# A change to a kernel

A Trainium2 kernel in raw Bass. Each change is traced through the code before it is run; then its result is given, and at the end why.

## The inputs

The reference program's inputs, by name, type and shape:

~~~text
x: float32 [8, 256, 512]
cond_2048: float32 [8, 512]
L0_cond_Wq: float32 [256, 256]
L0_cond_Wk: float32 [256, 256]
L0_cond_Wv: float32 [256, 256]
L0_cond_b: float32 [1]
L0_ffn_gate_W_packed: int32 [4096, 256]
L0_ffn_gate_scales: float32 [4096, 16]
L0_ffn_up_W_packed: int32 [4096, 256]
L0_ffn_up_scales: float32 [4096, 16]
L0_ffn_down_W_packed: int32 [512, 2048]
L0_ffn_down_scales: float32 [512, 128]
~~~

## The kernel

This version passes the check below. Parts that the changes do not touch are left out, as marked.

~~~python
from contextlib import ExitStack
import concourse.bass as bass
import numpy as np
from concourse import mybir
P = 128
B, C, T = 8, 256, 512
F = 4096
NHEAD, DH = 16, 16
CK = C // P
TT = T // P
BLOCK = 32
QUADS = NHEAD // 4
UNIT_HEADS = P // DH
HALF = 64
SLOTS = NHEAD // 2
SEED_ROW = 48
MAX_ROW = 51
STACK_ROWS = 53
SEED_Q = 1024.0
MASK_K = 32768.0
MAX_K = 16.0
SCORE_SCALE = DH ** -0.5
Y_SCALE = 64.0
W_SCALE = 64.0
I_SCALE = 64.0
CODE_SCALE = 2.0 ** 6
UNITS = F // P
GROUP = 4
CHUNKS = B * C // 512
STEPS = CHUNKS * UNITS
RING = 2 * GROUP
IN_RING = GROUP + 1
AHEAD_UNITS = 3
LAST_CHUNK = (CHUNKS - 1) * UNITS
LAST_SHARED = LAST_CHUNK // GROUP - 1
SOLO = 2
PAIRS = UNITS // 2
PAIR_RING = 3
BLOCKS = 7
A11, A12, A22, S3, S4, S1, S2 = range(BLOCKS)
B11, B21, B22, T1, T2, T3, T4 = range(BLOCKS)
PRODUCTS = ((A11, B11), (A12, B21), (S2, T2), (S1, T1), (S3, T3), (S4, B22), (A22, T4))
C11, C12, C21, C22 = range(4)
SUMS_AT, SUMS_TURN, SUMS_END = 30 * 8, 31, 94
HALVED = 4
WORDS = 2 * P + 2 * P + 256
DQ_STEPS = 3
STACK_DMAS = 10
MAX_DMAS = 2
def build(nc, x, mask, bias, wq, wk, wv, packed, scales, out):
    f32, f16, f8, u32 = mybir.dt.float32, mybir.dt.float16, mybir.dt.float8e4, mybir.dt.uint32
    ALU, ACT, AX = mybir.AluOpType, mybir.ActivationFunctionType, mybir.AxisListType
    ctx = ExitStack()
    with ctx:
        def sb(name, shape, dt):
            return ctx.enter_context(nc.sbuf_tensor(name, shape, dt))
        def ps(name, shape, dt):
            return ctx.enter_context(nc.psum_tensor(name, shape, dt))
        def sem(name):
            return ctx.enter_context(nc.semaphore(name))
# ... lines 61 to 72 left out
        f_dram = nc.dram_tensor("w_whole", [UNITS, P, 2, 512], f32, kind="Internal").ap()
        s_dram = nc.dram_tensor("w_sums", [PAIRS, P, 4, 2, 512], f16, kind="Internal").ap()
        w_dram = nc.dram_tensor("w_parts", [UNITS, P, 2, 2, WORDS], f16, kind="Internal").ap()
        big = sb("big", [P, 8192], f32)
        p_exp = big[:, :].rearrange("p (k e i q) -> p k e i q", k=TT, e=2, i=2)
        p_new = big[:, 0:2048].rearrange("p (n e q) -> p n e q", n=2, e=2)
        p_half = big[:, 2048:8192].bitcast(f16).rearrange("p (s c e i q) -> p s c e i q", s=3, c=2, e=2, i=2)
        pair_c = big[:, 0:4096].rearrange("p (r m n t) -> p r m n t", r=2, m=2, n=4)
        u2 = big[:, 4096:4608].rearrange("p (m t) -> p m t", m=2)
        pair_in = [big[:, 4608 + i * 1536:6144 + i * 1536].bitcast(f16).rearrange("p (r w) -> p r w", r=PAIR_RING)
                   for i in range(2)]
        acc = sb("acc", [P, 4, T], f32)
        stack = NHEAD * T
        wide = sb("wide", [P, 3 * stack], f16)
        q_stack = wide[:, 0:stack].rearrange("p (b s q) -> p b s q", b=2, q=T)
        k_stack = wide[:, stack:2 * stack].rearrange("p (b s q) -> p b s q", b=2, q=T)
        fast_w = [store[:, 0:BLOCKS * 1024].rearrange("p (n a w) -> p n a w", n=BLOCKS, a=2) for store in (
            dq[:, 0:BLOCKS * 512].bitcast(f16), wide[:, 0:BLOCKS * 1024], wide[:, BLOCKS * 1024:2 * BLOCKS * 1024])]
        v_words = TT * NHEAD * 32
        v_rows = wide[:, 2 * stack:2 * stack + 2 * v_words].bitcast(f32).rearrange(
            "p (u n d) -> p u n d", u=2, n=TT * UNIT_HEADS)
        v_half = wide[:, 2 * stack:2 * stack + 2 * v_words].rearrange(
            "p (u n c d) -> p u n c d", u=2, n=TT * UNIT_HEADS, c=2)
        parts = wide[:, 2 * stack + 2 * v_words:].rearrange("p (u n q) -> p u n q", u=2, q=T)
        qk = [[[parts[:, u, 2 * s + i, :] for i in range(2)] for u in range(2)] for s in range(2)]
# ... lines 98 to 101 left out
        gelu = sb("gelu", [P, 2, T], f32)
        inter = sb("inter", [P, T], f32)
# ... lines 104 to 129 left out
        any_dram = nc.dram_tensor("any_keys", [B, 1], f32, kind="Internal").ap()
        seed_dram = nc.dram_tensor("seed_rows", [B, 3, T], f16, kind="Internal").ap()
        qk_dram = nc.dram_tensor("qk_parts", [2, 4, DH, UNIT_HEADS, T], f16, kind="Internal").ap()
        psum = ps("psum", [P, 8, 512], f32)
        p_av, p_misc = psum[:, 6, :], psum[:, 7, :]
        def part_bank(n):
            return psum[:, n % 4, :]
        def score_bank(b, i):
            return 2 * i if b < SOLO else 0
        def out_bank(j, r):
            return psum[:, 2 + r % 2 if j < LAST_SHARED else 4 + r, :]
# ... lines 141 to 195 left out
        s_f_s = sem("s_f_s")
        s_hi_s = sem("s_hi_s")
        s_lo_s = sem("s_lo_s")
        s_out = sem("s_out")
        t_step = sem("t_step")
        fast_in = [sem(f"fast_in{i}") for i in range(PAIR_RING)]
        part_mm = sem("part_mm")
        part_kept = sem("part_kept")
        part_sum = sem("part_sum")
        pair_gelu = sem("pair_gelu")
        pair_inter = sem("pair_inter")
        pair_hi = sem("pair_hi")
        pair_lo = sem("pair_lo")
        gate_mm = sem("gate_mm")
        up_mm = sem("up_mm")
        gelu_s = sem("gelu_s")
        inter_s = sem("inter_s")
        in_hi_s = sem("in_hi_s")
        in_lo_s = sem("in_lo_s")
        sum_mm = sem("sum_mm")
# ... lines 216 to 220 left out
        AHEAD = 10
        PLAN = (
# ... lines 223 to 231 left out
        SHARED_PLAN = (
# ... lines 233 to 241 left out
        WORK = ("Q0", "K0", "Q1", "K1", "V0", "V1")
# ... lines 243 to 262 left out
        def of_batch(b, g):
            return (b, g) if g < 4 else (b + 1, g - 4)
        def of_side(side, g):
            return side if g < 4 else 1 - side
        def head_of(g, e, i):
            return 8 * (g // 2) + 4 * e + 2 * (g % 2) + i
        def v_at(g, e, i, k):
            h = head_of(g, e, i)
            return h // UNIT_HEADS, UNIT_HEADS * k + h % UNIT_HEADS
        def attention():
            for b in range(B):
                yield b, 0, "any", None
                for g in range(QUADS):
                    for step, arg in plan(g, b == 0, b == B - 1, b >= SOLO):
                        yield b, g, step, arg
            for step in "| A2 | A3 | AO | | Y | YN | |".split():
                yield B, 0, step, None
        def ffn(c):
            for u in range(UNITS * c, UNITS * (c + 1)):
                for step in ("G0", "G1", "G2", "G3", "U0", "U1", "U2", "U3"):
                    yield u, step, None
                if u >= GROUP and u % GROUP == 0:
                    for r in range(4):
                        for i in range(GROUP):
                            yield u, "D", (u // GROUP - 1, r, i)
        def last_chunk():
            late = []
            for r in range(PAIRS):
# ... lines 291 to 293 left out
                            yield r - 1, late.pop(0), None
                        yield r, "product", (n, m)
                    if (r, n) == (0, 1):
                        for row in range(4):
                            for i in range(GROUP):
                                yield r, "D", (LAST_SHARED, row, i)
                late = ["gelu", "inter", "halves"]
                if r % 2 == 0 and r > 0:
                    for row in range(4):
                        for i in range(GROUP):
                            if i == 1 and late:
                                yield r, late.pop(0), None
                            yield r, "D", (LAST_SHARED + r // 2, row, i)
            for step in late:
                yield PAIRS - 1, step, None
            for i in range(GROUP):
                for row in range(4):
                    yield PAIRS, "D", (STEPS // GROUP - 1, row, i)
        def schedule():
            steps = list(attention())
            ready = []
# ... lines 315 to 338 left out
        def wait_from(eng, sem, value):
            if not isinstance(value, int) or value > 0:
                eng.wait_ge(sem, value)
        def wait_apart(eng, spare, sem, value):
            eng.wait_ge(sem, value)
            eng.reg_mov(spare, 0)
        def half_slot(b, g, k):
            return (4 * (4 * (b - HALVED) + g) + k) % 3
        def v_slice(u):
            return v_half[:, u]
        def group_free(eng, n):
            wait_from(eng, sum_mm, 4 * (n // GROUP - 1))
        def pair(value):
            return float(np.array([value, value], np.float16).view(np.float32)[0])
        def load_x(sp, b):
            sp.dma_start(x_in, x[b].rearrange("(k p) t -> p k t", p=P)).then_inc(x_loaded, 16)
        def load_unit(sp, n):
            wait_from(sp, w_f_s, n - 1)
            sp.dma_start(dq_nibbles[:, n % 2, 1], packed[n]).then_inc(dq_in[n % 2], 16)
            sp.dma_start(dq_scales[:, n % 2],
                         scales[n].unsqueeze(1).broadcast_to([8, 16, WORDS])).then_inc(dq_in[n % 2], 16)
        def spill_unit(sp, n):
            sp.wait_ge(w_lo_s, n + 1)
            sp.dma_start(w_dram[n], w_ring[:, n % RING]).then_inc(w_out[n % RING], 16)
        def reload_unit(sp, n):
            group_free(sp, n)
            if n < UNITS + RING:
                sp.wait_ge(w_out[n % RING], 16 * (UNITS // RING))
            if n < LAST_CHUNK:
                sp.dma_start(w_ring[:, n % RING], w_dram[n % UNITS]).then_inc(w_in[n % RING], 16)
            else:
                sp.dma_start(w_ring[:, n % RING, :, :, 512:WORDS], w_dram[n % UNITS, :, :, :, 512:WORDS]).then_inc(
                    w_in[n % RING], 16)
        def spill_whole(sp, n):
            sp.wait_ge(w_f_s, n + 1)
            sp.dma_start(f_dram[n], dq_w[:, :, 0:512]).then_inc(f_out, 16)
        def load_pair(sp, p):
            if p == 0:
                sp.wait_ge(w_lo_s, UNITS)
            else:
                sp.wait_ge(s_lo_s, 2 * p)
            sp.wait_ge(f_out, 16 * UNITS)
            for i in range(2):
                for h in range(2):
                    sp.dma_start(pair_w[:, i, h].rearrange("p (e w) -> p e w", e=2),
                                 f_dram[2 * p + i, :, :, 256 * h:256 * h + 256]).then_inc(pair_w_in, 16)
        def spill_sums(sp, p, i):
            sp.wait_ge(s_lo_s, 2 * p + i + 1)
            sp.dma_start(s_dram[p, :, 2 * i:2 * i + 2], s_half[:, i]).then_inc(s_out, 16)
        def load_fast(sp, r):
            if r == 0:
                sp.wait_ge(s_f_s, 4 * PAIRS)
            elif r < PAIR_RING:
                sp.wait_ge(score_mm, 8 * 4 * B)
            else:
                sp.wait_ge(part_mm, len(PRODUCTS) * (r - PAIR_RING + 1))
            sp.wait_ge(s_out, 32 * PAIRS)
            slot = fast_w[r % PAIR_RING]
            for block, n, h in ((A11, 2 * r, 0), (A12, 2 * r, 1), (A22, 2 * r + 1, 1)):
                sp.dma_start(slot[:, block].rearrange("p a (e w) -> p (a e) w", e=2),
                             w_dram[n, :, :, :, 256 * h:256 * h + 256].rearrange("p a e w -> p (a e) w")).then_inc(
                                 fast_in[r % PAIR_RING], 16)
            sp.dma_start(slot[:, S3:BLOCKS], s_dram[r]).then_inc(fast_in[r % PAIR_RING], 16)
        def weight_sums(pool, p, n):
            even, odd = pair_w[:, 0], pair_w[:, 1]
            if n == 0:
                wait_apart(pool, pool_spare, pair_w_in, 64 * p + 64)
            else:
                wait_apart(pool, pool_spare, s_f_s, 4 * p + n)
            dst, a, b, op = ((even[:, 0], even[:, 0], odd[:, 0], ALU.subtract),
                             (s_sums[:, 1], odd[:, 1], even[:, 0], ALU.subtract),
                             (even[:, 1], even[:, 1], s_sums[:, 1], ALU.subtract),
                             (s_sums[:, 0], odd[:, 0], odd[:, 1], ALU.add))[n]
            nc.gpsimd.tensor_tensor(dst, a, b, op).then_inc(s_f_s, 1)
        def sums_of(i):
            return s_sums if i else pair_w[:, 0]
        def sums_hi(act, p, i):
            act.wait_ge(s_f_s, 4 * p + 4)
            wait_from(act, s_out, 32 * p)
            nc.scalar.activation(s_half[:, i, :, 0], sums_of(i), ACT.Copy, scale=CODE_SCALE * W_SCALE).then_inc(s_hi_s, 1)
        def sums_lo(dve, p, i):
            dve.wait_ge(s_hi_s, 2 * p + i + 1)
            nc.vector.scalar_tensor_tensor(out=s_half[:, i, :, 1], in0=sums_of(i), scalar=CODE_SCALE * W_SCALE,
                                           in1=s_half[:, i, :, 0], op0=ALU.mult, op1=ALU.subtract).then_inc(s_lo_s, 1)
        def quad_of(y, g):
            return y[:, :, g // 2 * P:g // 2 * P + P].rearrange(
                "p t (e l c) -> p t e l c", e=2, l=2)[:, :, :, g % 2, :]
        def sums_turn(u, step):
            at = 8 * u + 4 * (step[0] == "U") + int(step[1:]) - SUMS_AT if step != "D" else -1
            return divmod(at, SUMS_TURN) if 0 <= at < SUMS_TURN * (PAIRS + 1) and u < SUMS_END else (None, None)
        def store_rows(sp, c):
            for r in range(4):
                sp.wait_ge(acc_add, 4 * ((c + 1) * UNITS // GROUP - 1) + r + 1)
                sp.dma_start(out[(4 * c + r) * P:(4 * c + r + 1) * P, :], acc[:, r, :]).then_inc(stored, 16)
        def load_rows(sp, c):
            wait_from(sp, stored, 64 * c)
            sp.dma_start(acc[:, :, :], x.rearrange("b (k p) t -> p (b k) t", p=P)[:, 4 * c:4 * c + 4, :]).then_inc(acc_in, 16)
        def store_qk(sp, b, u, side):
            sp.wait_ge(qk_lo, 4 * b + 2 * u + side + 1)
            for n in (2 * side, 2 * side + 1):
                sp.dma_start(qk_dram[u, n].rearrange("r h q -> h r q"), parts[:, u, n]).then_inc(qk_out[u], 16)
# ... lines 440 to 450 left out
        def fill_stack(sp, b, side, u, again):
            sp.wait_ge(qk_out[u], 64 * b + 64)
            if again:
                sp.wait_ge(score_mm, 32 * (b - 2) + 16 * u + 16)
            for e in range(2):
                fill_half(sp, b, side, u, e)
        def move_max(sp, b, side, g):
            sp.wait_ge(max_lo_s, 4 * b + g + 1)
            for i in range(2):
                sp.dma_start(q_stack[MAX_ROW + i::HALF, side, 2 * g:2 * g + 2, :].rearrange(
                    "e h (t q) -> e (h t) q", q=P), max_rows[i][:, :]).then_inc(max_in, 16)
        def weight_f(pool, n):
            pool.wait_ge(dq_step, DQ_STEPS * n + DQ_STEPS)
            wait_from(pool, w_lo_s, n)
            wait_from(pool, f_out, 16 * n)
            nc.gpsimd.tensor_tensor(dq_w, dq_code.bitcast(f8),
                                    dq_scales[:, n % 2].unsqueeze(1).broadcast_to([P, 2, WORDS]),
                                    ALU.mult).then_inc(w_f_s, 1)
        def weight_hi(act, n):
            if n >= RING:
                group_free(act, n)
                act.wait_ge(w_out[n % RING], 16 * (n // RING))
            act.wait_ge(w_f_s, n + 1)
            nc.scalar.activation(w_ring[:, n % RING, 0], dq_w, ACT.Copy,
                                 scale=CODE_SCALE * W_SCALE).then_inc(w_hi_s, 1)
        def weight_lo(dve, n):
            dve.wait_ge(w_hi_s, n + 1)
            nc.vector.scalar_tensor_tensor(out=w_ring[:, n % RING, 1], in0=dq_w, scalar=CODE_SCALE * W_SCALE,
                                           in1=w_ring[:, n % RING, 0], op0=ALU.mult,
                                           op1=ALU.subtract).then_inc(w_lo_s, 1)
# ... lines 481 to 496 left out
        def _(sp):
# ... lines 498 to 522 left out
            for kind, b, g, step, arg in schedule():
                if kind == "ffn":
# ... lines 525 to 533 left out
                    elif step == "U0" and c and u % UNITS == 1:
                        store_rows(sp, c - 1)
                    elif step == "G2" and c and u % UNITS == 2:
                        load_rows(sp, c)
                    elif step == "U3" and u + AHEAD_UNITS < UNITS:
                        spill_whole(sp, u + AHEAD_UNITS)
                    elif step == "G1" and u == SUMS_END:
                        load_fast(sp, 0)
                    p, at = sums_turn(u, step)
                    if at == 8 and p < PAIRS:
                        load_pair(sp, p)
                    elif at == 1 and p > 0:
                        spill_sums(sp, p - 1, 0)
# ... lines 547 to 578 left out
        def _(pool):
# ... lines 580 to 590 left out
            def split_y(b, g):
                q = 4 * b + g
                if b >= 4:
                    pool.wait_ge(up_mm, UNITS * (b // 2 - 1))
                wait_apart(pool, pool_spare, y_norm, q + 1)
                if b == B - 1:
                    split_sums(q, g)
                    return
                hi, lo = (quad_of(y[:, :, b % 4 * C:b % 4 * C + C], g) for y in (y_hi, y_lo))
                f = y_f[:, :, :].rearrange("p t (e c) -> p t e c", e=2)
                nc.gpsimd.tensor_copy(hi, f).then_inc(y_hi_s, 1)
                wait_apart(pool, pool_spare, y_hi_s, q + 1)
                nc.gpsimd.tensor_tensor(lo, f, hi, ALU.subtract).then_inc(y_lo_s, 1)
            def split_sums(q, g):
# ... lines 605 to 621 left out
                wait_apart(pool, pool_spare, t_step, done + 8)
            def sums_low(g):
                t_hi, t_lo = (quad_of(part, g) for part in t_parts)
                wait_apart(pool, pool_spare, y_hi_s, 4 * (B - 1) + g + 1)
                nc.gpsimd.tensor_tensor(t_lo, t_f.rearrange("p n k (e c) -> p (n k) e c", e=2), t_hi,
                                        ALU.subtract).then_inc(y_lo_s, 1)
            def x_low(b):
                pool.wait_ge(x_hi_s, b + 1)
                nc.gpsimd.tensor_tensor(x_parts[1], x_in, x_parts[0],
                                        ALU.subtract).then_inc(x_lo_s, 1)
            def p_high(b, g, k, i):
                kk = 4 * (4 * b + g) + k
                pool.wait_ge(av_done, kk - 2)
                wait_apart(pool, pool_spare, exp_done, 2 * kk + i + 1)
                nc.gpsimd.tensor_copy(p_half[:, half_slot(b, g, k), 0, :, i], p_new[:, i]).then_inc(p_hi_s, 1)
            def clear_v(u):
                wait_apart(pool, pool_spare, av_done, 16 * (HALVED - 1) + 8 * u + 8)
                nc.gpsimd.memset(v_slice(u)[:, :, 0, DH:32], 0.0).then_inc(v_cleared, 1)
                wait_apart(pool, pool_spare, v_cleared, u + 1)
                nc.gpsimd.memset(v_slice(u)[:, :, 0, DH:DH + 1], 1.0 / Y_SCALE).then_inc(v_summed, 1)
            x_low(0)
            def inter_low(u):
                wait_apart(pool, pool_spare, in_hi_s, u + 1)
                nc.gpsimd.tensor_tensor(in_lo[:, u % IN_RING, :], inter[:, :], in_hi[:, u % IN_RING, :],
                                        ALU.subtract).then_inc(in_lo_s, 1)
            for kind, b, g, step, arg in schedule():
                if kind == "ffn":
# ... lines 649 to 652 left out
                        weight_f(pool, u + AHEAD_UNITS)
                    p, at = sums_turn(u, step)
                    if p != PAIRS and at in (18, 20, 22, 24):
                        weight_sums(pool, p, (at - 18) // 2)
                elif kind == "fast":
                    if (b, step, arg) == (0, "product", (1, 0)):
                        inter_low(LAST_CHUNK - 1)
                    elif step == "halves":
                        wait_apart(pool, pool_spare, pair_hi, b + 1)
                        nc.gpsimd.tensor_tensor(pair_in[1][:, b % PAIR_RING], pair_c[:, b % 2, 1].rearrange("p n t -> p (n t)"),
                                                pair_in[0][:, b % PAIR_RING], ALU.subtract).then_inc(pair_lo, 1)
                elif step == "YN":
                    split_y(*((b, g - 1) if g else (b - 1, 3)))
                    if b == B:
                        sums_low(3)
                elif step == "A0" and b == B - 1 and g:
                    sums_low(g - 1)
                elif step == "XH":
                    x_low(b + 1)
                elif step[0] == "S" and b >= HALVED:
                    p_high(b, g, int(step[1]), int(step[2]))
# ... lines 674 to 678 left out
        def _(act):
            def qk_part(b, side, u, first, bank):
                n = 4 * b + 2 * u + side
                if not first:
                    act.wait_ge(qk_out[u], 64 * b)
                    if side == 0 and u == 0:
                        act.wait_ge(any_set, b + 1)
                act.wait_ge(qk_proj, n + 1)
                scale = (1.0 if first else 1.0 / W_SCALE) if side else any_now[:, :]
                nc.scalar.activation(qk[side][u][0], bank, ACT.Copy, scale=scale).then_inc(qk_hi, 1)
# ... lines 689 to 699 left out
            def x_high(b):
                act.wait_ge(x_loaded, 16 * b + 16)
                wait_from(act, v_proj, 2 * b)
                nc.scalar.copy(x_parts[0], x_in).then_inc(x_hi_s, 1)
            def max_part(b, g, first):
                q = 4 * b + g
                act.wait_ge(max_t, q + 1)
                if not (first and g == 0):
                    act.wait_ge(max_in, 16 * MAX_DMAS * q)
                nc.scalar.activation(max_rows[0][:, :], p_misc[0:16, 0:P], ACT.Copy,
                                     scale=-1.0 / MAX_K).then_inc(max_hi_s, 1)
# ... lines 711 to 730 left out
            max_part(0, 0, True)
            def sums_high(g):
                act.wait_ge(t_step, 8 * g + 8)
                nc.scalar.copy(quad_of(t_parts[0], g), t_f.rearrange("p n k (e c) -> p (n k) e c", e=2)).then_inc(y_hi_s, 1)
            def copy_av(q):
                act.wait_ge(av_done, 4 * q + 4)
                wait_from(act, y_t, q)
                nc.scalar.copy(av_sb[:, :], p_av).then_inc(av_out, 1)
            def gelu_part(u):
                act.wait_ge(gate_mm, u + 1)
                wait_from(act, inter_s, u - 1)
                nc.scalar.activation(gelu[:, u % 2, :], psum[:, 2, :], ACT.Gelu_apprx_tanh,
                                     scale=1.0 / (Y_SCALE * W_SCALE)).then_inc(gelu_s, 1)
            def inter_high(u):
                act.wait_ge(inter_s, u + 1)
                if u >= IN_RING:
                    act.wait_ge(sum_mm, 4 * ((u - IN_RING) // GROUP + 1))
                nc.scalar.copy(in_hi[:, u % IN_RING, :], inter[:, :]).then_inc(in_hi_s, 1)
            for kind, b, g, step, arg in schedule():
                if kind == "ffn":
# ... lines 751 to 758 left out
                    if p != PAIRS and at in (28, 30):
                        sums_hi(act, p, (at - 28) // 2)
                    continue
                if kind == "fast":
                    c = pair_c[:, b % 2]
                    if (b, step, arg) == (0, "product", (0, 0)):
                        inter_high(LAST_CHUNK - 1)
                    elif step == "product" and arg == (0, 1):
                        act.wait_ge(part_mm, len(PRODUCTS) * b + 1)
                        wait_from(act, pair_lo, b - 1)
                        nc.scalar.copy(c[:, :, C22], part_bank(len(PRODUCTS) * b).rearrange(
                            "p (m t) -> p m t", m=2)).then_inc(part_kept, 1)
                    elif step == "gelu":
                        act.wait_ge(part_sum, len(PRODUCTS) * b + len(PRODUCTS))
                        nc.scalar.activation(c[:, 0], c[:, 0], ACT.Gelu_apprx_tanh,
                                             scale=1.0 / (Y_SCALE * W_SCALE)).then_inc(pair_gelu, 1)
                    elif step == "halves":
                        act.wait_ge(pair_inter, b + 1)
                        if b >= PAIR_RING:
                            act.wait_ge(sum_mm, 4 * (LAST_SHARED + 1 + (b - PAIR_RING) // 2 + 1))
                        nc.scalar.copy(pair_in[0][:, b % PAIR_RING], c[:, 1].rearrange("p n t -> p (n t)")).then_inc(pair_hi, 1)
                    continue
                q, first = 4 * b + g, b == 0
                if step[0] == "S":
                    k, i = int(step[1]), int(step[2])
                    act.wait_ge(score_mm, 8 * q + 2 * k + i + 1)
                    wait_from(act, av_done, 4 * q - 3 + k)
# ... lines 786 to 792 left out
                    nc.scalar.activation(p_exp[:, k, :, i], psum[:, bank:bank + 2, :], ACT.Exp,
                                         scale=SCORE_SCALE).then_inc(exp_done, 1)
                elif step == "AO":
                    copy_av(q - 1)
                elif step == "A0" and b == B - 1 and g:
                    sums_high(g - 1)
                elif step == "YN" and b == B:
                    sums_high(3)
                elif step == "MH":
                    max_part(*of_batch(b, g + 1), False)
                elif step == "MV":
                    nb, ng = of_batch(b, g + 1)
                    move_max(act, nb, of_side(b % 2, g + 1), ng)
                elif step[0:2] in WORK and step[2] == "h":
# ... lines 807 to 816 left out
        def _(dve):
# ... lines 818 to 823 left out
            nc.vector.reduce_max(any_b, mask_b, AX.X).then_inc(dve_own, 1)
            nc.vector.tensor_scalar(mask_s, mask_b, 1.0, MASK_K, ALU.subtract, ALU.mult).then_inc(dve_own, 1)
            nc.vector.tensor_scalar(bias_s, bias_b, 1.0 / (SCORE_SCALE * SEED_Q), None, ALU.mult).then_inc(dve_own, 1)
            dve.wait_ge(dve_own, 3)
            nc.vector.tensor_scalar(seed[:, 0, :], mask_s, any_b, None, ALU.mult).then_inc(dve_own, 1)
            nc.vector.tensor_scalar(bias_s, bias_s, any_b, None, ALU.mult).then_inc(dve_own, 1)
            dve.wait_ge(dve_own, 5)
            nc.vector.tensor_copy(bias_hi, bias_s).then_inc(dve_own, 1)
            dve.wait_ge(dve_own, 6)
            nc.vector.tensor_tensor(bias_lo, bias_s, bias_hi, ALU.subtract).then_inc(dve_own, 1)
            nc.vector.tensor_scalar(mask_s, mask_b, 0.0, None, ALU.mult).then_inc(dve_own, 1)
            dve.wait_ge(dve_own, 8)
            nc.vector.tensor_scalar(seed[:, 1, :], mask_s, bias_hi, None, ALU.add).then_inc(setup, 1)
            nc.vector.tensor_scalar(seed[:, 2, :], mask_s, bias_lo, None, ALU.add).then_inc(setup, 1)
            def qk_part(b, side, u, bank, first):
                n = 4 * b + 2 * u + side
                dve.wait_ge(qk_hi, n + 1)
                scale = (1.0 if first else 1.0 / W_SCALE) if side else any_now[:, :]
                nc.vector.scalar_tensor_tensor(out=qk[side][u][1], in0=bank, scalar=scale, in1=qk[side][u][0],
                                               op0=ALU.mult, op1=ALU.subtract).then_inc(qk_lo, 1)
            def reduce_maximum(b, g, n):
                q = 4 * b + g
                if n == 0:
                    wait_from(dve, max_t, q - 1)
                dve.wait_ge(max_mm, 16 * q + n + 1)
                column = 8 * (n % 2) + n // 2
                nc.vector.reduce_max(maxima[:, g % 2, column:column + 1], psum[:, 4 + n % 2, :], AX.X).then_inc(max_red, 1)
            def reduce_pair(b, g, n, bank):
                q = 4 * b + g
                if n == 0:
                    wait_from(dve, max_t, q - 1)
                dve.wait_ge(max_mm, 16 * q + n + 2)
                nc.vector.reduce_max(maxima[:, g % 2, n // 2:n // 2 + 9:8], psum[:, bank:bank + 2, :],
                                     AX.X).then_inc(max_red, 2)
            def max_part(b, g):
                q = 4 * b + g
                dve.wait_ge(max_hi_s, q + 1)
                nc.vector.scalar_tensor_tensor(out=max_rows[1][:, :], in0=p_misc[0:16, 0:P], scalar=-1.0 / MAX_K,
                                               in1=max_rows[0][:, :], op0=ALU.mult,
                                               op1=ALU.subtract).then_inc(max_lo_s, 1)
            def normalise(q):
                dve.wait_ge(y_t, q + 1)
                nc.vector.reciprocal(y_rec[:, :, :], y_rows[:, :, :, DH]).then_inc(y_rec_s, 1)
                dve.wait_ge(y_rec_s, q + 1)
                wait_from(dve, y_lo_s, q)
                nc.vector.tensor_tensor(y_f[:, :, :].rearrange("p k (h d) -> p k h d", h=4), y_rows[:, :, :, 0:DH],
                                        y_rec[:, :, :].unsqueeze(3).broadcast_to([P, TT, 4, DH]),
                                        ALU.mult).then_inc(y_norm, 1)
# ... lines 872 to 886 left out
            def inter_part(u):
                dve.wait_ge(gelu_s, u + 1)
                dve.wait_ge(up_mm, u + 1)
                wait_from(dve, in_lo_s, u)
                nc.vector.scalar_tensor_tensor(out=inter[:, :], in0=psum[:, 3, :],
                                               scalar=I_SCALE / (Y_SCALE * W_SCALE),
                                               in1=gelu[:, u % 2, :], op0=ALU.mult, op1=ALU.mult).then_inc(inter_s, 1)
            def add_rows(j, r):
                dve.wait_ge(sum_mm, 4 * j + r + 1)
                if j % (UNITS // GROUP) == 0:
                    dve.wait_ge(acc_in, 16 * (j // (UNITS // GROUP)) + 16)
                else:
                    dve.wait_ge(acc_add, 4 * (j - 1) + r + 1)
                nc.vector.scalar_tensor_tensor(out=acc[:, r, :], in0=out_bank(j, r), scalar=1.0 / (I_SCALE * W_SCALE),
                                               in1=acc[:, r, :], op0=ALU.mult, op1=ALU.add).then_inc(acc_add, 1)
            def sum_part(r, n):
                c, at = pair_c[:, r % 2], len(PRODUCTS) * r
                bank = part_bank(at + n).rearrange("p (m t) -> p m t", m=2)
                dve.wait_ge(part_mm, at + n + 1)
                if n == 1:
                    dve.wait_ge(part_kept, r + 1)
                else:
                    dve.wait_ge(part_sum, at + {2: 1, 3: 2, 4: 3, 5: 5, 6: 6}[n])
                if n == 2:
                    nc.vector.tensor_tensor(u2, bank, c[:, :, C22], ALU.add).then_inc(part_sum, 1)
                    return
                if n == 4:
                    nc.vector.tensor_tensor(c[:, :, C21], bank, u2, ALU.add).then_inc(part_sum, 1)
                dst, src = {1: (C11, C22), 3: (C12, None), 4: (C22, C12), 5: (C12, C12), 6: (C21, C21)}[n]
                nc.vector.tensor_tensor(c[:, :, dst], bank, u2 if src is None else c[:, :, src], ALU.add).then_inc(part_sum, 1)
            def p_low(b, g, k, i):
                kk = 4 * (4 * b + g) + k
                dve.wait_ge(p_hi_s, 2 * (kk - 16 * HALVED) + i + 1)
                dve.wait_ge(av_done, kk - 2)
                slot = p_half[:, half_slot(b, g, k), :, :, i]
                nc.vector.tensor_tensor(slot[:, 1], p_new[:, i], slot[:, 0], ALU.subtract).then_inc(p_lo_s, 1)
            def v_low(b, u):
                dve.wait_ge(v_hi_s, 2 * (b - HALVED) + u + 1)
                nc.vector.scalar_tensor_tensor(out=v_slice(u)[:, :, 1, 0:DH],
                                               in0=p_misc.rearrange("p (n d) -> p n d", d=DH),
                                               scalar=1.0 / W_SCALE, in1=v_slice(u)[:, :, 0, 0:DH],
                                               op0=ALU.mult, op1=ALU.subtract).then_inc(v_ready, 1)
            late = None
            for kind, b, g, step, arg in schedule():
# ... lines 931 to 947 left out
                elif kind == "fast":
                    if step == "D" and arg[2] == GROUP - 1:
                        add_rows(arg[0], arg[1])
                    elif step == "product" and arg[0] and arg[1]:
                        sum_part(b, arg[0])
                    elif step == "inter":
                        c = pair_c[:, b % 2]
                        dve.wait_ge(pair_gelu, b + 1)
                        nc.vector.scalar_tensor_tensor(out=c[:, 1], in0=c[:, 1], scalar=I_SCALE / (Y_SCALE * W_SCALE),
                                                       in1=c[:, 0], op0=ALU.mult, op1=ALU.mult).then_inc(pair_inter, 1)
                elif step == "any":
                    if b < B - 1:
                        nc.vector.tensor_copy(any_now[:, :], any_key[:, b + 1:b + 2]).then_inc(any_set, 1)
                elif step == "m":
                    if b < SOLO:
                        reduce_maximum(*of_batch(b, arg[0]), arg[1])
# ... lines 964 to 978 left out
        def _(pe):
            def first_qk(side, u, bank):
                for k in range(CK):
                    last = nc.tensor.matmul(bank, w_proj[side][:, k, u * P:(u + 1) * P], x_in[:, k, :],
                                            start=(k == 0), stop=(k == CK - 1))
                last.then_inc(qk_proj, 1)
            def first_v():
                for t in range(TT):
                    for k in range(CK):
                        last = nc.tensor.matmul(p_misc[:, t * P:(t + 1) * P], x_in[:, k, t * P:(t + 1) * P],
                                                w_proj[2][:, k, 0:P], start=(k == 0), stop=(k == CK - 1))
                last.then_inc(v_proj, 1)
            def project_qk(side, u, k):
                for n, (i, j) in enumerate(((0, 0), (0, 1), (1, 0))):
                    last = nc.tensor.matmul(p_misc, w_parts[side][i][:, k, u * P:(u + 1) * P], x_parts[j][:, k, :],
                                            start=(k == 0 and n == 0), stop=(k == CK - 1 and n == 2))
                if k == CK - 1:
                    last.then_inc(qk_proj, 1)
# ... lines 997 to 1005 left out
            def max_tile(b, side, g, n, bank):
                if n == 0:
                    pe.wait_ge(stack_in[g // 2], 16 * STACK_DMAS * b + 16 * STACK_DMAS)
                e, i, t = n % 2, n // 8, n // 2 % 4
                rows, s = slice(HALF * e, HALF * e + MAX_ROW), 2 * g + i
                nc.tensor.matmul(psum[:, bank + e, :], q_stack[rows, side, s, t * P:(t + 1) * P],
                                 k_stack[rows, side, s, :], start=True, stop=True).then_inc(max_mm, 1)
            def early_tile(g, n):
                if (g, n) == (0, 2):
                    pe.wait_ge(qk_lo, 4)
                if n % 2 == 0:
                    wait_from(pe, max_red, 16 * g + n - 2)
                max_tile(0, 0, g, n, 4 - n // 2 % 2 * 2)
            def lone_tile(b, side, g, n):
                pe.wait_ge(max_red, 16 * (4 * b + g) + n - 1)
                max_tile(b, side, g, n, 4)
            def tile_pair(b, side, g, n):
                pe.wait_ge(max_red, 16 * (4 * b + g) + n)
                max_tile(b, side, g, n, 4)
                max_tile(b, side, g, n + 1, 4)
            def transpose_maxima(b, g):
                pe.wait_ge(max_red, 16 * (4 * b + g) + 16)
                nc.tensor.transpose(p_misc[0:16, 0:P], maxima[:, g % 2, :], ident[:, :]).then_inc(max_t, 1)
# ... lines 1029 to 1068 left out
            def transpose_y(q):
                pe.wait_ge(av_out, q + 1)
                for t in range(TT):
                    last = nc.tensor.transpose(p_av[:, t * P:(t + 1) * P], av_sb[:, t * P:(t + 1) * P], ident[:, :])
                last.then_inc(y_t, 1)
# ... lines 1074 to 1087 left out
            def three_products(dst, u, m, k):
                w, c = w_ring[:, u % RING], u // UNITS % 2
                cols = slice((k // 2 * 2 + m) * P, (k // 2 * 2 + m) * P + P)
                hi, lo = (y[:, k, 512 * c:512 * c + 512] for y in (y_hi, y_lo))
                nc.tensor.matmul(dst, w[:, 0, k % 2, cols], hi, start=(k == 0), stop=False)
                nc.tensor.matmul(dst, w[:, 0, k % 2, cols], lo, start=False, stop=False)
                return nc.tensor.matmul(dst, w[:, 1, k % 2, cols], hi, start=False, stop=(k == TT - 1))
            def wait_bank(u, used, freed):
                if u > GROUP and u % GROUP == 1:
                    pe.wait_ge(acc_add, 4 * (u // GROUP - 1) + used + 3)
                else:
                    wait_from(pe, freed, u)
# ... lines 1100 to 1111 left out
            def up(u, k):
                if k == 0:
                    wait_bank(u, 1, inter_s)
                last = three_products(psum[:, 3, :], u, 1, k)
                if k == TT - 1:
                    last.then_inc(up_mm, 1)
            def down(j, r, i):
                u = GROUP * j + i
                if r == 0 and j <= LAST_SHARED:
                    pe.wait_ge(in_lo_s, u + 1)
                elif r == 0:
                    for n in (u - u % 2, u - u % 2 + 1):
                        pe.wait_ge(w_in[n % RING], 16 * (n // RING - UNITS // RING) + 16)
                    pe.wait_ge(pair_lo, (u - LAST_CHUNK) // 2 + 1)
                if i == 0:
                    if j == LAST_SHARED and r == 2:
                        pe.wait_ge(y_norm, 4 * B)
                    if j > LAST_SHARED:
                        pe.wait_ge(acc_add, 4 * (j - 1) + r + 1)
                    elif j < LAST_SHARED:
                        if r < 2:
                            pe.wait_ge((gelu_s, inter_s)[r], GROUP * j + GROUP + 1)
                        else:
                            pe.wait_ge(acc_add, 4 * j + r - 1)
                slot = u % RING - u % 2
                w_hi, w_lo = (w_ring[:, slot:slot + 2, p, u % 2, 4 * P:4 * P + 256] for p in range(2))
                dst, rows = out_bank(j, r), slice(r * P, (r + 1) * P)
                if j <= LAST_SHARED:
                    v_hi, v_lo = (v[:, u % IN_RING, rows] for v in (in_hi, in_lo))
                else:
                    n = (u - LAST_CHUNK) // 2 % PAIR_RING
                    v_hi, v_lo = (v[:, n, T * (u % 2):T * (u % 2) + T][:, rows] for v in pair_in)
                nc.tensor.matmul(dst, v_hi, w_hi, start=(i == 0), stop=False)
                nc.tensor.matmul(dst, v_hi, w_lo, start=False, stop=False)
                last = nc.tensor.matmul(dst, v_lo, w_hi, start=False, stop=(i == GROUP - 1))
                if i == GROUP - 1:
                    last.then_inc(sum_mm, 1)
            def product(r, n, m):
                t = len(PRODUCTS) * r + n
                if m == 0:
                    if n == 0:
                        pe.wait_ge(fast_in[r % PAIR_RING], 64 * (r // PAIR_RING) + 64)
                    if t < 2:
                        pe.wait_ge(exp_done, 32 * B)
                    if t == 2:
                        pe.wait_ge(y_lo_s, 4 * B)
                    if t < 2:
                        pe.wait_ge(y_lo_s, 4 * (B - 1))
                    elif t < 4:
                        pe.wait_ge((gelu_s, inter_s)[t - 2], LAST_CHUNK)
                    elif (t - 4) % len(PRODUCTS) == 0:
                        pe.wait_ge(part_kept, (t - 4) // len(PRODUCTS) + 1)
                    else:
                        q, k = divmod(t - 4, len(PRODUCTS))
                        pe.wait_ge(part_sum, len(PRODUCTS) * q + {1: 1, 2: 2, 3: 3, 4: 5, 5: 6, 6: 7}[k])
                block, moving = PRODUCTS[n]
                dst = part_bank(t)[:, C * m:C * m + C]
# ... lines 1169 to 1231 left out
def by_parity(a, axis):
    shape = a.shape
    a = a.reshape(*shape[:axis], shape[axis] // 256, 128, 2, *shape[axis + 1:])
    return a.swapaxes(axis + 1, axis + 2).reshape(shape)
def kernel(**inputs):
# ... lines 1237 to 1240 left out
    def ffn_units(gate, up, down):
        r = gate.shape[0] // 2
        gu = np.stack([a.reshape(2, r, F // P, P).transpose(2, 1, 0, 3) for a in (gate, up)], axis=3).reshape(F // P, r, 4 * P)
        d = down.reshape(F // 256, r, 2, 256).transpose(0, 2, 1, 3).reshape(F // P, r, 256)
        return np.ascontiguousarray(np.concatenate([gu, d], axis=2))
# ... lines 1246 to 1260 left out
    args = {k: nc.dram_tensor(k, v.shape, mybir.dt.from_np(v.dtype), kind="ExternalInput").ap()
            for k, v in arrays.items()}
    out = nc.dram_tensor("out", (B * C, T), mybir.dt.float32, kind="ExternalOutput").ap()
# ... lines 1264 to 1268 left out
~~~

## The check

Each version is built for the chip and then run in the instruction-level simulator with its race detector on. The run must end, and the outputs must be finite and agree with the reference within bounds. A version can fail by a data race, a semaphore race, a deadlock, NaN or inf, wrong values, a read of memory that it has not written, or a refusal by the build. The simulator fills memory that was never written with NaN and refuses most reads of bytes that still belong to an earlier tile.

## Change 1, to the kernel above

~~~diff
--- before.py
+++ after.py
@@ -36,12 +36,13 @@
 SOLO = 2
 PAIRS = UNITS // 2
 PAIR_RING = 3
+INTER_RING = 4
 BLOCKS = 7
 A11, A12, A22, S3, S4, S1, S2 = range(BLOCKS)
 B11, B21, B22, T1, T2, T3, T4 = range(BLOCKS)
 PRODUCTS = ((A11, B11), (A12, B21), (S2, T2), (S1, T1), (S3, T3), (S4, B22), (A22, T4))
 C11, C12, C21, C22 = range(4)
-SUMS_AT, SUMS_TURN, SUMS_END = 30 * 8, 31, 94
+SUMS_AT, SUMS_TURN, SUMS_END = 31 * 8, 31, 94
 HALVED = 4
 WORDS = 2 * P + 2 * P + 256
 DQ_STEPS = 3
@@ -79,8 +80,6 @@
         p_half = big[:, 2048:8192].bitcast(f16).rearrange("p (s c e i q) -> p s c e i q", s=3, c=2, e=2, i=2)
         pair_c = big[:, 0:4096].rearrange("p (r m n t) -> p r m n t", r=2, m=2, n=4)
         u2 = big[:, 4096:4608].rearrange("p (m t) -> p m t", m=2)
-        pair_in = [big[:, 4608 + i * 1536:6144 + i * 1536].bitcast(f16).rearrange("p (r w) -> p r w", r=PAIR_RING)
-                   for i in range(2)]
         acc = sb("acc", [P, 4, T], f32)
         stack = NHEAD * T
         wide = sb("wide", [P, 3 * stack], f16)
@@ -88,6 +87,8 @@
         k_stack = wide[:, stack:2 * stack].rearrange("p (b s q) -> p b s q", b=2, q=T)
         fast_w = [store[:, 0:BLOCKS * 1024].rearrange("p (n a w) -> p n a w", n=BLOCKS, a=2) for store in (
             dq[:, 0:BLOCKS * 512].bitcast(f16), wide[:, 0:BLOCKS * 1024], wide[:, BLOCKS * 1024:2 * BLOCKS * 1024])]
+        pair_in = [wide[:, (2 * BLOCKS + i * INTER_RING) * 1024:(2 * BLOCKS + (i + 1) * INTER_RING) * 1024].rearrange(
+            "p (r w) -> p r w", r=INTER_RING) for i in range(2)]
         v_words = TT * NHEAD * 32
         v_rows = wide[:, 2 * stack:2 * stack + 2 * v_words].bitcast(f32).rearrange(
             "p (u n d) -> p u n d", u=2, n=TT * UNIT_HEADS)
@@ -199,6 +200,7 @@
         s_out = sem("s_out")
         t_step = sem("t_step")
         fast_in = [sem(f"fast_in{i}") for i in range(PAIR_RING)]
+        fast_sums = [sem(f"fast_sums{i}") for i in range(PAIR_RING)]
         part_mm = sem("part_mm")
         part_kept = sem("part_kept")
         part_sum = sem("part_sum")
@@ -206,6 +208,7 @@
         pair_inter = sem("pair_inter")
         pair_hi = sem("pair_hi")
         pair_lo = sem("pair_lo")
+        last_lo = sem("last_lo")
         gate_mm = sem("gate_mm")
         up_mm = sem("up_mm")
         gelu_s = sem("gelu_s")
@@ -297,15 +300,22 @@
                         for row in range(4):
                             for i in range(GROUP):
                                 yield r, "D", (LAST_SHARED, row, i)
-                late = ["gelu", "inter", "halves"]
-                if r % 2 == 0 and r > 0:
+                    if (r, n) == (PAIRS - 1, 5):
+                        yield r, "gelu", 0
+                if r == PAIRS - 1:
+                    for step, half in (("inter", 0), ("gelu", 1), ("halves", 0), ("inter", 1), ("halves", 1)):
+                        yield r, step, half
+                else:
+                    late = ["gelu", "inter", "halves"]
+                if r % 2 == 0 and 0 < r < PAIRS - 2:
                     for row in range(4):
                         for i in range(GROUP):
                             if i == 1 and late:
                                 yield r, late.pop(0), None
                             yield r, "D", (LAST_SHARED + r // 2, row, i)
-            for step in late:
-                yield PAIRS - 1, step, None
+            for row in range(4):
+                for i in range(GROUP):
+                    yield PAIRS, "D", (STEPS // GROUP - 2, row, i)
             for i in range(GROUP):
                 for row in range(4):
                     yield PAIRS, "D", (STEPS // GROUP - 1, row, i)
@@ -387,18 +397,18 @@
             sp.dma_start(s_dram[p, :, 2 * i:2 * i + 2], s_half[:, i]).then_inc(s_out, 16)
         def load_fast(sp, r):
             if r == 0:
-                sp.wait_ge(s_f_s, 4 * PAIRS)
+                sp.wait_ge(s_lo_s, 2 * PAIRS)
             elif r < PAIR_RING:
                 sp.wait_ge(score_mm, 8 * 4 * B)
             else:
                 sp.wait_ge(part_mm, len(PRODUCTS) * (r - PAIR_RING + 1))
-            sp.wait_ge(s_out, 32 * PAIRS)
             slot = fast_w[r % PAIR_RING]
             for block, n, h in ((A11, 2 * r, 0), (A12, 2 * r, 1), (A22, 2 * r + 1, 1)):
                 sp.dma_start(slot[:, block].rearrange("p a (e w) -> p (a e) w", e=2),
                              w_dram[n, :, :, :, 256 * h:256 * h + 256].rearrange("p a e w -> p (a e) w")).then_inc(
                                  fast_in[r % PAIR_RING], 16)
-            sp.dma_start(slot[:, S3:BLOCKS], s_dram[r]).then_inc(fast_in[r % PAIR_RING], 16)
+            sp.wait_ge(s_out, 32 * PAIRS)
+            sp.dma_start(slot[:, S3:BLOCKS], s_dram[r]).then_inc(fast_sums[r % PAIR_RING], 16)
         def weight_sums(pool, p, n):
             even, odd = pair_w[:, 0], pair_w[:, 1]
             if n == 0:
@@ -423,6 +433,11 @@
         def quad_of(y, g):
             return y[:, :, g // 2 * P:g // 2 * P + P].rearrange(
                 "p t (e l c) -> p t e l c", e=2, l=2)[:, :, :, g % 2, :]
+        def part_of(half):
+            return slice(None) if half is None else slice(2 * half, 2 * half + 2)
+        def in_slot(i, r, half):
+            v = pair_in[i][:, r % INTER_RING].rearrange("p (n t) -> p n t", n=4)
+            return v[:, part_of(half)]
         def sums_turn(u, step):
             at = 8 * u + 4 * (step[0] == "U") + int(step[1:]) - SUMS_AT if step != "D" else -1
             return divmod(at, SUMS_TURN) if 0 <= at < SUMS_TURN * (PAIRS + 1) and u < SUMS_END else (None, None)
@@ -537,7 +552,7 @@
                         load_rows(sp, c)
                     elif step == "U3" and u + AHEAD_UNITS < UNITS:
                         spill_whole(sp, u + AHEAD_UNITS)
-                    elif step == "G1" and u == SUMS_END:
+                    elif step == "U2" and u == SUMS_END - 1:
                         load_fast(sp, 0)
                     p, at = sums_turn(u, step)
                     if at == 8 and p < PAIRS:
@@ -656,15 +671,14 @@
                         weight_sums(pool, p, (at - 18) // 2)
                 elif kind == "fast":
                     if (b, step, arg) == (0, "product", (1, 0)):
+                        sums_low(3)
                         inter_low(LAST_CHUNK - 1)
-                    elif step == "halves":
+                    elif step == "halves" and arg is None:
                         wait_apart(pool, pool_spare, pair_hi, b + 1)
-                        nc.gpsimd.tensor_tensor(pair_in[1][:, b % PAIR_RING], pair_c[:, b % 2, 1].rearrange("p n t -> p (n t)"),
-                                                pair_in[0][:, b % PAIR_RING], ALU.subtract).then_inc(pair_lo, 1)
+                        nc.gpsimd.tensor_tensor(in_slot(1, b, None), pair_c[:, b % 2, 1], in_slot(0, b, None),
+                                                ALU.subtract).then_inc(pair_lo, 1)
                 elif step == "YN":
                     split_y(*((b, g - 1) if g else (b - 1, 3)))
-                    if b == B:
-                        sums_low(3)
                 elif step == "A0" and b == B - 1 and g:
                     sums_low(g - 1)
                 elif step == "XH":
@@ -762,6 +776,7 @@
                 if kind == "fast":
                     c = pair_c[:, b % 2]
                     if (b, step, arg) == (0, "product", (0, 0)):
+                        sums_high(3)
                         inter_high(LAST_CHUNK - 1)
                     elif step == "product" and arg == (0, 1):
                         act.wait_ge(part_mm, len(PRODUCTS) * b + 1)
@@ -769,14 +784,14 @@
                         nc.scalar.copy(c[:, :, C22], part_bank(len(PRODUCTS) * b).rearrange(
                             "p (m t) -> p m t", m=2)).then_inc(part_kept, 1)
                     elif step == "gelu":
-                        act.wait_ge(part_sum, len(PRODUCTS) * b + len(PRODUCTS))
-                        nc.scalar.activation(c[:, 0], c[:, 0], ACT.Gelu_apprx_tanh,
+                        act.wait_ge(part_sum, len(PRODUCTS) * b + (6 if arg == 0 else 7))
+                        nc.scalar.activation(c[:, 0, part_of(arg)], c[:, 0, part_of(arg)], ACT.Gelu_apprx_tanh,
                                              scale=1.0 / (Y_SCALE * W_SCALE)).then_inc(pair_gelu, 1)
                     elif step == "halves":
-                        act.wait_ge(pair_inter, b + 1)
-                        if b >= PAIR_RING:
-                            act.wait_ge(sum_mm, 4 * (LAST_SHARED + 1 + (b - PAIR_RING) // 2 + 1))
-                        nc.scalar.copy(pair_in[0][:, b % PAIR_RING], c[:, 1].rearrange("p n t -> p (n t)")).then_inc(pair_hi, 1)
+                        act.wait_ge(pair_inter, b + 1 + (arg == 1))
+                        if b >= INTER_RING:
+                            act.wait_ge(sum_mm, 4 * (LAST_SHARED + 1 + (b - INTER_RING) // 2 + 1))
+                        nc.scalar.copy(in_slot(0, b, arg), c[:, 1, part_of(arg)]).then_inc(pair_hi, 1)
                     continue
                 q, first = 4 * b + g, b == 0
                 if step[0] == "S":
@@ -796,8 +811,6 @@
                     copy_av(q - 1)
                 elif step == "A0" and b == B - 1 and g:
                     sums_high(g - 1)
-                elif step == "YN" and b == B:
-                    sums_high(3)
                 elif step == "MH":
                     max_part(*of_batch(b, g + 1), False)
                 elif step == "MV":
@@ -952,9 +965,14 @@
                         sum_part(b, arg[0])
                     elif step == "inter":
                         c = pair_c[:, b % 2]
-                        dve.wait_ge(pair_gelu, b + 1)
-                        nc.vector.scalar_tensor_tensor(out=c[:, 1], in0=c[:, 1], scalar=I_SCALE / (Y_SCALE * W_SCALE),
-                                                       in1=c[:, 0], op0=ALU.mult, op1=ALU.mult).then_inc(pair_inter, 1)
+                        n = part_of(arg)
+                        dve.wait_ge(pair_gelu, b + 1 + (arg == 1))
+                        nc.vector.scalar_tensor_tensor(out=c[:, 1, n], in0=c[:, 1, n], scalar=I_SCALE / (Y_SCALE * W_SCALE),
+                                                       in1=c[:, 0, n], op0=ALU.mult, op1=ALU.mult).then_inc(pair_inter, 1)
+                    elif step == "halves" and arg is not None:
+                        dve.wait_ge(pair_hi, b + 1 + arg)
+                        nc.vector.tensor_tensor(in_slot(1, b, arg), pair_c[:, b % 2, 1, part_of(arg)], in_slot(0, b, arg),
+                                                ALU.subtract).then_inc(last_lo, 1)
                 elif step == "any":
                     if b < B - 1:
                         nc.vector.tensor_copy(any_now[:, :], any_key[:, b + 1:b + 2]).then_inc(any_set, 1)
@@ -1122,7 +1140,10 @@
                 elif r == 0:
                     for n in (u - u % 2, u - u % 2 + 1):
                         pe.wait_ge(w_in[n % RING], 16 * (n // RING - UNITS // RING) + 16)
-                    pe.wait_ge(pair_lo, (u - LAST_CHUNK) // 2 + 1)
+                    if u < STEPS - 2:
+                        pe.wait_ge(pair_lo, (u - LAST_CHUNK) // 2 + 1)
+                    else:
+                        pe.wait_ge(last_lo, u - STEPS + 3)
                 if i == 0:
                     if j == LAST_SHARED and r == 2:
                         pe.wait_ge(y_norm, 4 * B)
@@ -1139,7 +1160,7 @@
                 if j <= LAST_SHARED:
                     v_hi, v_lo = (v[:, u % IN_RING, rows] for v in (in_hi, in_lo))
                 else:
-                    n = (u - LAST_CHUNK) // 2 % PAIR_RING
+                    n = (u - LAST_CHUNK) // 2 % INTER_RING
                     v_hi, v_lo = (v[:, n, T * (u % 2):T * (u % 2) + T][:, rows] for v in pair_in)
                 nc.tensor.matmul(dst, v_hi, w_hi, start=(i == 0), stop=False)
                 nc.tensor.matmul(dst, v_hi, w_lo, start=False, stop=False)
@@ -1150,7 +1171,9 @@
                 t = len(PRODUCTS) * r + n
                 if m == 0:
                     if n == 0:
-                        pe.wait_ge(fast_in[r % PAIR_RING], 64 * (r // PAIR_RING) + 64)
+                        pe.wait_ge(fast_in[r % PAIR_RING], 48 * (r // PAIR_RING) + 48)
+                    if n == 2:
+                        pe.wait_ge(fast_sums[r % PAIR_RING], 16 * (r // PAIR_RING) + 16)
                     if t < 2:
                         pe.wait_ge(exp_done, 32 * B)
                     if t == 2:
~~~

### Trace

1. The hunks in order.
 - Constants: `INTER_RING = 4` is new. `SUMS_AT` goes from 240 to 248.
 - `pair_in` leaves `big` and becomes a ring of 4 in `wide`.
 - Semaphores `fast_sums[0..2]` and `last_lo` are new.
 - `last_chunk`: pair 15 is cut in halves, and the D group of r = 14 moves to the end.
 - `load_fast`: waits `s_lo_s`; the `s_out` wait moves below the A blocks; the S blocks count on `fast_sums`.
 - Helpers `part_of` and `in_slot` are new.
 - SP calls `load_fast(sp, 0)` at U2 of unit 93.
 - Pool and ACT: `sums_low(3)` and `sums_high(3)` move from "YN" to the first products; the pair steps take a half.
 - DVE: "inter" takes a half; a DVE "halves" step is new.
 - PE: `down` waits `pair_lo` or `last_lo` and uses `INTER_RING`; `product` waits 48 and 16.

2. Bytes of the new `pair_in`. `stack` = 16·512 = 8192, so `wide` has 24576 columns of f16. `pair_in[0]` is 14336:18432 and `pair_in[1]` is 18432:22528, each 4 × 1024. `fast_w[2]` ends at 14336, so the loaded weights are not touched. The new range covers the end of `k_stack` (to 16384), `v_half` (16384:20480) and `parts` u = 0 (20480:22528).

3. Are attention readers finished before the first write? ACT "halves" for b = 0 waits `pair_inter` 1, from DVE after `pair_gelu` 1, from ACT after `part_sum` 7. DVE reaches that through `part_mm`, counted by PE after product t = 2 waited `y_lo_s` 32. That value needs all 32 quads normalised, so the last AV products had finished, and the scores before them. `parts` is read by `store_qk` DMAs; `fill_stack` waits `qk_out[u]` 64b+64 before the fill, and PE waits on the stack. Every visible reader is ordered by waits. Lines 61-72 and 98-101, which may name further aliases, are left out.

4. Ring reuse. For b = 4, "halves" waits `sum_mm` 4·(23+1+0+1) = 100; pair 0 is read by j = 24, whose fourth row gives 4·24+4 = 100. For b = 9: 4·(24+2+1) = 108; pair 5 belongs to j = 26, ending at 108. For b = 15: 4·(24+5+1) = 120; pair 11 belongs to j = 29, ending at 120. The Pool or DVE write of the low part follows ACT's `pair_hi`, so it inherits that wait.

5. Can those waits block for ever? j = 24 is issued at r = 2, and j = 29 at r = 12. "halves" for b = 14 and 15 therefore waits on PE work placed earlier. j = 30 and 31 come after r = 15, and nothing in steps b ≤ 15 waits for their sums. Late steps of r = 14 now stay for r = 15's products, the place where r = 0 and every odd r already leave theirs. The popping lines 291 to 293 are partly left out, so the exact n is not known.

6. Groups of D steps: r = 2, 4, ..., 12 give j = 24 to 29; then 30 and 31 follow explicitly. None is lost or repeated. j = 30 reads pairs 12 and 13, waiting `pair_lo` 13 and 14. j = 31 waits `pair_lo` 15 for units 124 and 125; unit 126 waits `last_lo` 126−128+3 = 1 and unit 127 waits 2. Pool increments `pair_lo` for b = 0..14, exactly 15 times, and DVE increments `last_lo` twice.

7. PSUM in the tail: `out_bank(j, r)` is bank 4+r. In j = 31 the four rows interleave, one open group per bank, so one group's start cannot clear another's bits. Before its start, row r waits `acc_add` 4·30+r+1, the evacuation of j = 30 from the same bank. For j = 30 it waits 4·29+r+1. No read meets a write in one bank.

8. Half 0 of pair 15: are C11 and C12 final at `part_sum` +6? The increments are n = 1 → 1 (C11), 2 → 2 (u2), 3 → 3 (C12), 4 → 5 (C21, C22, reading C12), 5 → 6 (C12). After 6, C11 and C12 are final; n = 6 touches C21 only. Half 1 waits 7. Normal pairs have `arg` None, and `6 if arg == 0 else 7` yields 7.

9. Counts of the tail. `pair_gelu` is 15 after b = 14, then 16 and 17; "inter" waits 16 and 17. ACT "halves" waits `pair_inter` 16 and 17. DVE "halves" waits `pair_hi` 16 and 17. Streams: ACT runs gelu0, gelu1, halves0, halves1; DVE runs sum_part(15,6), inter0, halves0, inter1, halves1. inter0 releases ACT halves0, which releases DVE halves0, and then the same for half 1. There is no cycle. These counts presume that r = 14's gelu precedes the new step at n = 5, in the hidden popping lines.

10. Is DVE's reread of its own output safe? The Trainium skill's VectorE page warns that the pipeline drain does not make a same-engine read-after-write safe. Here inter0 increments `pair_inter`, ACT waits it, and DVE waits ACT's `pair_hi`, so completion has been observed. PE sees ACT's high part through `pair_hi`, DVE and `last_lo`.

11. Shapes. `in_slot` gives [P,4,256] or [P,2,256], equal to `c[:, 1, part_of(arg)]`. Half 0 fills columns 0:512, which unit 126 reads; half 1 fills 512:1024, for unit 127. All operands are SBUF, f32 and f16, starting at partition 0, legal for DVE, ACT and Pool.

12. `load_fast` counts: three A DMAs of 16 make 48, one S DMA makes 16; the PE waits are 48·(r//3)+48 and 16·(r//3)+16. Products 0 and 1 use A11 and A12; the first sum block, S2, is at n = 2, where `fast_sums` is waited. A refill waits `part_mm` 7·(r−2), so increments of two loads into one slot cannot mix.

13. Does loading the A blocks before `s_out` overwrite something? They take the first 1536 words of `dq`. `s_lo_s` 32 says that all reads of `pair_w` and `s_sums` by ACT and DVE are over. Only the last spill DMA, reading `s_half`, is still unordered with them. Where `s_half` lies is left out. The S blocks wait for `s_out`, so only an `s_half` inside those 1536 words would be hurt; no printed line places it there.

14. The turn shift. The largest `at` is at U3 of u = 93: 744+7−248 = 503 = 16·31+7. Turn 16 keeps `at` 0 to 7, where it had 0 to 15. `spill_sums(p − 1, 0)` at 1 fits. `load_fast(sp, 0)` stands at U2 of 93, `at` = 6; the second spill must come before it on SP or `s_out` never reaches 512. Its line is left out (547 on). With `sums_hi` at 28 and 30, a second spill at a small `at` is consistent. `load_pair(0)` falls at 256, u = 32 G0, after all units are spilled.

15. The moved sums. ACT `sums_high(3)` waits `t_step` 32 from Pool's YN, ahead of Pool's `sums_low(3)`. PE products 0 and 1 do not need it (`y_lo_s` 28); product 2 waits 32. D of j = 23 waits `in_lo_s`, which follows `sums_low(3)` on Pool. The order is acyclic provided AO and YN precede the first product in `schedule`, whose body is partly left out. `normalise(31)` needs only `y_lo_s` 31, from `sums_low(2)`.

16. Weighing. Every printed count, ring wait and shape closes. The riskiest new access is ACT's first copy into `pair_in[0]` over old `k_stack` bytes; the waits of step 3 close it. What remains is hidden: the place of `s_half`, the second spill's turn and the pop positions. A fault there would show as a race or a deadlock. The forecast is a pass.

Verdict before the run: it passes the check (chance of passing: 71 in 100).

### Result

The version passed the check.

## Why change 1 passed

A near version failed with a semaphore race:

~~~text
SemaphoreRace: PE (I-17329) waits for semaphore $191 pair_lo >= 15, which can be met by Pool (I-2558) (incremented it to 15) and also by DVE (I-7657) (incremented it to 16), DVE (I-7661) (incremented it to 17): on hardware the wait may pass after either.
~~~

From that version to this one:

~~~diff
--- before.py
+++ after.py
@@ -209,4 +209,5 @@
         pair_hi = sem("pair_hi")
         pair_lo = sem("pair_lo")
+        last_lo = sem("last_lo")
         gate_mm = sem("gate_mm")
         up_mm = sem("up_mm")
@@ -972,5 +973,5 @@
                         dve.wait_ge(pair_hi, b + 1 + arg)
                         nc.vector.tensor_tensor(in_slot(1, b, arg), pair_c[:, b % 2, 1, part_of(arg)], in_slot(0, b, arg),
-                                                ALU.subtract).then_inc(pair_lo, 1)
+                                                ALU.subtract).then_inc(last_lo, 1)
                 elif step == "any":
                     if b < B - 1:
@@ -1140,5 +1141,8 @@
                     for n in (u - u % 2, u - u % 2 + 1):
                         pe.wait_ge(w_in[n % RING], 16 * (n // RING - UNITS // RING) + 16)
-                    pe.wait_ge(pair_lo, (u - LAST_CHUNK) // 2 + 1 + (u == STEPS - 1))
+                    if u < STEPS - 2:
+                        pe.wait_ge(pair_lo, (u - LAST_CHUNK) // 2 + 1)
+                    else:
+                        pe.wait_ge(last_lo, u - STEPS + 3)
                 if i == 0:
                     if j == LAST_SHARED and r == 2:
~~~

The split of pair 15 is where it could most easily have broken: its low halves are now made on DVE, while Pool still makes those of pairs 0 to 14. Where an increment that a wait does not count could stand in for one that it counts, as with the increments of 1 here, the wait is safe only if that increment is ordered after the wait or after the increments that it counts, and nothing orders DVE's first after PE's wait or after Pool's 15th. DVE "halves" 0 waits `pair_hi` 16, from ACT. The last ACT wait on Pool is `wait_from(act, pair_lo, b - 1)`, which for b = 15 asks for 14.

The near version let DVE use `pair_lo` too. Its message names that pair: PE waits `pair_lo >= 15`, met by Pool's increment (I-2558) or DVE's (I-7657, I-7661). PE could start unit 124 while Pool was still writing pair 14's low part.

This version sends DVE's two increments to `.then_inc(last_lo, 1)` and splits the wait: `if u < STEPS - 2` keeps `pair_lo`, with Pool alone behind it; units 126 and 127 wait `last_lo` 1 and 2, with DVE alone behind it. The rule, one count met by different increments, comes from the check and the message; the missing order comes from the code.

On a chip. No chip run of this version is shown, and a pass in the simulator leaves that open.

The trace in hindsight. Step 6 decided it: Pool raises `pair_lo` "exactly 15 times" and DVE raises `last_lo` twice, so each wait has one engine behind it. It counted this without asking whether the two engines are ordered, and step 16 called another access the riskiest.

Step 5 is false in "every odd r already leave theirs": r = 15 has no later products, and the old code ran its steps in `for step in late` after the loop; it holds for odd r up to 13. Step 13 counts one spill too few in "Only the last spill DMA": for pair 15 `sums_hi` waits only `s_out` 480, so in the printed code both of that pair's spills may still be reading `s_half` when the A blocks load.

Steps 3, 5, 9, 13, 14 and 15 lean on left-out lines. The pass settles, for the simulator, the pop positions, the second spill's turn and the place of `s_half`.

To carry over. When part of a repeated job moves to another engine, list every engine that increments each semaphore it signals, and check that the code orders each increment that a wait does not count after that wait or after the increments that it counts, or that each engine has its own semaphore.
